# A change to a kernel

A Trainium2 kernel in raw Bass. Each change is traced through the code before it is run; then its result is given, and at the end why.

## The inputs

The reference program's inputs, by name, type and shape:

~~~text
L0_attn_q: float32 [8, 512, 256]
L0_attn_k: float32 [1, 1024, 256]
L0_attn_v: float32 [1, 1024, 256]
L0_attn_scale_factor: float32 [1]
L0_attn_dropout_p: float32 [1]
L0_ffn_Wfc_s: float32 [256, 1024]
L0_ffn_bfc_s: float32 [1024]
L0_ffn_Wproj_s: float32 [1024, 256]
L0_ffn_bproj_s: float32 [256]
L0_ffn_Wr: float32 [256, 8]
L0_ffn_Wfc: float32 [8, 256, 1024]
L0_ffn_bfc: float32 [8, 1024]
L0_ffn_Wproj: float32 [8, 1024, 256]
L0_ffn_bproj: float32 [8, 256]
~~~

## The kernel

This version passes the check below. Parts that the changes do not touch are left out, as marked.

~~~python
from contextlib import ExitStack, contextmanager
import concourse.bass as bass
from concourse import mybir
TOKENS, D = 4096, 256
BATCH, QLEN, KEYS = 8, 512, 1024
HID, EXPERTS, TOP = 1024, 8, 2
P = 128
TILE = 256
SUB = TILE // P
DC = D // P
HC = HID // P
BANKS = 4
SHARED = TOKENS // TILE
BLK_SHIFT = 7
BLOCKS = (TOKENS * TOP + EXPERTS * (P - 1)) // P
FULLS = (BLOCKS - EXPERTS) // 2
HALVES = BLOCKS - 2 * FULLS
ROUTED = FULLS + HALVES
MIXED = 2 * HALVES
CAP = TOKENS + P
SPARE = EXPERTS * CAP
QT = TOKENS // P
KC = KEYS // P
KH = KC // 2
# ... lines 25 to 30 stand in the diff
GATHERS = 4
X_LOADS = ((0, 1), (1, 1), (2, 2), (4, 4), (8, 4), (12, 4))
def is_half(j):
    return j < MIXED and j % 2 == 1
def moe_attention_block(nc, q, k, v, wfc_s, bfc_s, wproj_s, bproj_s, wr, wfc, bfc, wproj, bproj, out):
    f32, f16 = mybir.dt.float32, mybir.dt.float16
    i32, u32 = mybir.dt.int32, mybir.dt.uint32
    ALU = mybir.AluOpType
    ACT = mybir.ActivationFunctionType
    AX = mybir.AxisListType.X
    ds = bass.ds
# ... lines 42 to 44 left out
    v_rows = v.rearrange("b s d -> (b s) d")
    wfc_rows = wfc.rearrange("e c n -> (e c) n")
    wproj_rows = wproj.rearrange("e h n -> (e h) n")
    bfc_rows = bfc.rearrange("e (h p) -> (e h) p", p=P)
# ... lines 49 to 56 stand in the diff
    ctx = ExitStack()
    with ctx:
        def sb(name, shape, dt):
            return ctx.enter_context(nc.sbuf_tensor(name, shape, dt))
        def sem(name):
            return ctx.enter_context(nc.semaphore(name))
        def sem2(name):
            return [sem(name + "_even"), sem(name + "_odd")]
        def sb2(name, shape, dt):
            return [sb(name + str(n), shape, dt) for n in range(2)]
        ident_h = sb("ident_h", [P, P], f16)
        ident_f = sb("ident_f", [P, P], f32)
        before = sb("before", [P, P], f16)
        ones_h = sb("ones_h", [P, P], f16)
        iota_e = sb("iota_e", [P, EXPERTS], f32)
        region = sb("region", [P, EXPERTS], f32)
# ... lines 73 to 79 stand in the diff
        stats = sb("stats", [P, SUB, 6], f32)
        mean_var = sb2("mean_var", [P, SUB, 2], f32)
# ... lines 82 to 88 stand in the diff
        top_v = sb("top_v", [P, SUB, 8], f32)
        top_i = sb("top_i", [P, SUB, 8], u32)
        chosen = sb("chosen", [P, SUB, TOP, EXPERTS], f32)
        mask = sb2("mask", [P, SUB, EXPERTS], f16)
        mask_sum = sb("mask_sum", [P, EXPERTS], f16)
        slot_of = sb("slot_of", [P, SUB, EXPERTS], f32)
        picked = sb("picked", [P, SUB, TOP, EXPERTS], f32)
        pos_i = sb2("pos_i", [P, SUB * TOP], i32)
# ... lines 97 to 105 stand in the diff
        w_shared = sb2("w_shared", [P, 4096], f16)
# ... lines 107 to 113 stand in the diff
        cnt = sb("cnt", [P, EXPERTS], f32)
        cnt_i = sb("cnt_i", [P, EXPERTS], i32)
        blk_i = sb("blk_i", [P, EXPERTS], i32)
        pair_i = sb("pair_i", [P, EXPERTS], i32)
# ... lines 118 to 122 left out
        base = sb("base", [P, 2, EXPERTS], f32)
        base_up = sb("base_up", [P, 2, EXPERTS], f32)
        past = sb("past", [1, ROUTED, EXPERTS], f32)
        past_up = sb("past_up", [1, ROUTED, EXPERTS], f32)
        step_e = sb("step_e", [1, ROUTED], f32)
        step_b = sb("step_b", [1, ROUTED], f32)
        step_r = sb("step_r", [1, ROUTED], f32)
        tab_e = sb("tab_e", [1, ROUTED], i32)
        tab_x = sb("tab_x", [1, ROUTED], i32)
        tab_pad = sb("tab_pad", [1, EXPERTS], i32)
        k_t = sb("k_t", [P, 2 * DC, KEYS], f16)
        v_split = sb("v_split", [P, 2, KC, D], f16)
        scale_b = sb2("scale_b", [P, KEYS], f32)
        prob = sb2("prob", [P, KEYS], f32)
        row_max = sb2("row_max", [P, 1], f32)
        neg_max = sb2("neg_max", [P, 1], f32)
        row_sum = sb2("row_sum", [P, 1], f32)
        inv_sum = sb2("inv_sum", [P, 1], f32)
        p_t = sb2("p_t", [P, 2, KC, P], f16)
        gap_exp = sb("gap_exp", [P, QT], f32)
# ... lines 143 to 149 stand in the diff
        k_split = [t[:, :, :, :].rearrange("p h c n -> p (h c n)").rearrange("p (c n) -> p c n", c=KH) for t in p_t]
        v_stage = y_rows[:, :, :, :].rearrange("p g k d -> p (g k) d")
        ps_h = ctx.enter_context(nc.psum_tensor("ps_h", [P, BANKS * 512], f32))
        ps_v = ctx.enter_context(nc.psum_tensor("ps_v", [P, 1024], f32))
        ps_t = ctx.enter_context(nc.psum_tensor("ps_t", [P, 1024], f32))
        ps_y = [ps_v[:, a * 512:a * 512 + D] for a in range(2)]
        tr16 = ps_t[:, 0:512].bitcast(f16)
        misc = ps_t[:, 512:1024]
        side = [ps_v[:, a * 512:(a + 1) * 512] for a in range(2)]
        side16 = [t.bitcast(f16) for t in side]
# ... lines 160 to 165 left out
        s_const = sem("s_const")
        s_bias_in = sem("s_bias_in")
        s_wr_in = sem("s_wr_in")
        s_bpj_in = sem("s_bpj_in")
        s_x_in = [sem(f"s_x_in{n}") for n in range(len(X_LOADS))]
        s_row_out = sem2("s_row_out")
        s_w_in = sem2("s_w_in")
# ... lines 173 to 179 stand in the diff
        s_bfc_in = sem2("s_bfc_in")
        s_wpj_in = sem2("s_wpj_in")
        s_bpjx_in = sem2("s_bpjx_in")
        s_kv_in = sem2("s_kv_in")
        s_sc_in = sem2("s_sc_in")
        s_gat = [sem(f"s_gat{n}") for n in range(GATHERS)]
# ... lines 186 to 190 left out
        s_w0_in = sem2("s_w0_in")
        s_w0_sc = sem("s_w0_sc")
        s_w0_hi = sem2("s_w0_hi")
        s_w0_lo = sem2("s_w0_lo")
# ... lines 195 to 202 left out
        s_logit = sem("s_logit")
        s_ra = sem("s_ra")
        s_rank = sem("s_rank")
        s_rb = sem("s_rb")
# ... lines 207 to 213 stand in the diff
        s_mm1 = sem("s_mm1")
        s_gelu = sem("s_gelu")
        s_hhi = sem("s_hhi")
        s_hlo = sem("s_hlo")
        s_mm2 = sem("s_mm2")
        s_ev = sem("s_ev")
# ... lines 220 to 224 left out
        s_gate = sem("s_gate")
# ... lines 226 to 231 left out
        s_inv = sem("s_inv")
        s_pt = sem("s_pt")
        s_phi = sem("s_phi")
        s_plo = sem("s_plo")
# ... lines 236 to 243 stand in the diff
            def settle():
                wait_ge(eng, s, at[0])
            def link(ins, wait=False):
                ins.then_inc(s, 1)
                at[0] = at[0] + 1
                if wait:
                    settle()
            return link, settle
        def wait_ge(eng, s, value):
            eng.wait_ge(s, value)
            eng.nop(nofuse=True)
        @contextmanager
        def pairs(eng, first, end):
            with eng.Fori(0, (end - first) // 2) as m:
                yield eng.snap(m * 2 + first)
        def nth(n, par, each=16):
            return (n - par) * (each // 2) + each
        def rows(ap, first, n):
            return ap[ds(first, n), :].rearrange("(a p) d -> p a d", p=P)
        def stored(m):
            return 16 * ((m - 2) // 2)
        def job_of(i):
# ... lines 266 to 271 stand in the diff
            def load_x(n):
                first, count = X_LOADS[n]
                sp.dma_start(acc[:, first * SUB:(first + count) * SUB, :], rows(x_rows, first * TILE, count * TILE)
                             ).then_inc(s_x_in[n], 16)
            def load_job(m):
# ... lines 277 to 282 left out
                if n < EXPERTS:
                    src = wfc_rows[n * D:(n + 1) * D, :].rearrange("(c p) n -> p c n", p=P)
                else:
                    src = wproj_rows[(n - EXPERTS) * HID:(n - EXPERTS + 1) * HID, :].rearrange("(c p) n -> p c n", p=P)
                sp.dma_start(w_stage[par][:, :].rearrange("p (c n) -> p c n", c=DC if n < EXPERTS else HC), src
                             ).then_inc(s_w_in[par], 16)
            def store_job(m):
                n = m - 2
                wait_ge(sp, s_wlo, 2 * m)
                if n < EXPERTS:
                    dst = wpack[n * P:(n + 1) * P, 0:4096]
                else:
                    dst = wpack[(n - EXPERTS) * P:(n - EXPERTS + 1) * P, 4096:8192]
                sp.dma_start(dst, w_split[m % 2][:, :]).then_inc(s_w_out[m % 2], 16)
# ... lines 297 to 301 left out
            def load_scale(b):
# ... lines 303 to 306 left out
                src = key_scale[2 * b:2 * b + 2, :].rearrange("r n -> (r n)")
                sp.dma_start(scale_b[b % 2][:, :], src.partition_broadcast(P)).then_inc(s_sc_in[b % 2], 16)
# ... lines 309 to 314 left out
            load_x(1)
            sp.dma_start(w_stage[1][:, :].rearrange("p (c n) -> p c n", c=HC),
                         wproj_s.rearrange("(c p) n -> p c n", p=P)).then_inc(s_w_in[1], 16)
# ... lines 318 to 323 stand in the diff
            for n in range(2):
                sp.dma_start(prob[n][:, :].rearrange("p (c n) -> p c n", c=KH), rows(k_rows, n * KH * P, KH * P)
                             ).then_inc(s_kv_in[0], 16)
# ... lines 327 to 331 left out
            for i in range(1, NA):
                if i == 1:
                    load_scale(0)
                if i == 2:
                    sp.dma_start(v_stage, rows(v_rows, 0, KEYS)).then_inc(s_kv_in[1], 16)
# ... lines 337 to 347 left out
            for u in range(QT):
                k, phase = u // 3, u % 3
                i = NA + 1 + k
                if phase == 1 and i < SHARED:
# ... lines 352 to 360 left out
                if u == 25:
                    wait_ge(sp, s_table, PAD_ROWS)
                    for e in range(EXPERTS):
                        first_pad = sp.value_load(tab_pad[0:1, e:e + 1], min_val=0, max_val=SPARE - P)
                        sp.dma_start(rows(slots_x, first_pad, P), zeros[:, :, :]).then_inc(s_pad, 16)
            def expert_of(j):
                return sp.value_load(tab_e[0:1, ds(j, 1)], min_val=0, max_val=EXPERTS - 1)
            def load_weights(j, e, dst, first_col, loaded, always):
                def load():
                    sp.dma_start(dst[:, :], wpack[ds(e * P, P), first_col:first_col + 4096]).then_inc(loaded, 16)
# ... lines 371 to 378 left out
            def load_fc(j, par, first=False):
                if not first:
                    wait_ge(sp, s_mm1, BANKS * (R0 + j - 1))
                e = expert_of(j)
                load_weights(j, e, w_fc[par], 0, s_wfc_in[par], first)
                if not first:
                    wait_ge(sp, s_gelu, BANKS * (R0 + j - 1))
                sp.dma_start(b_fc[par][:, :], bfct_d[:, ds(e * HC, HC)]).then_inc(s_bfc_in[par], 16)
            def load_pj(j, par, first=False):
                if not first:
                    wait_ge(sp, s_mm2, 2 * (R0 + j - 1))
                e = expert_of(j)
# ... lines 391 to 416 stand in the diff
            wait_ge(sp, s_table, TABLE)
            load_fc(0, 0, first=True)
            for par in range(2):
                wait_ge(sp, s_scat[par], 32 * SHARED)
            wait_ge(sp, s_pad, 16 * (EXPERTS + SUB))
            load_slots(0, 0, False, first=True)
            load_slots(1, 1, True, first=True)
# ... lines 424 to 457 stand in the diff
            g = nc.gpsimd
            g.memset(ident_h[:, :], 0.0).then_inc(s_iota, 1)
            g.memset(ident_f[:, :], 0.0).then_inc(s_iota, 1)
            g.memset(before[:, :], 1.0).then_inc(s_iota, 1)
            wait_ge(pool, s_iota, 3)
            for t in (ident_h, ident_f):
                g.affine_select(out=t[:, :], in_=t[:, :], compare_op=ALU.not_equal, fill=1.0, base=0,
                                pattern=[[-1, P]], channel_multiplier=1).then_inc(s_const, 1)
            g.affine_select(out=before[:, :], in_=before[:, :], compare_op=ALU.is_gt, fill=0.0, base=0,
                            pattern=[[1, P]], channel_multiplier=-1).then_inc(s_const, 1)
            g.memset(ones_h[:, :], 1.0).then_inc(s_const, 1)
            g.iota(iota_e[:, :], pattern=[[1, EXPERTS]], base=0, channel_multiplier=0,
                   allow_small_or_imprecise_dtypes=True).then_inc(s_const, 1)
            g.iota(region[:, :], pattern=[[CAP, EXPERTS]], base=0, channel_multiplier=0,
                   allow_small_or_imprecise_dtypes=True).then_inc(s_const, 1)
            for t, full_each, half_each in ((step_no, 1, 1), (step_at, TILE, P)):
                g.iota(t[:, 0:FULLS], pattern=[[full_each, FULLS]], base=0, channel_multiplier=0,
                       allow_small_or_imprecise_dtypes=True).then_inc(s_const, 1)
# ... lines 476 to 482 stand in the diff
            def inv_std(i):
                par = i % 2
                wait_ge(pool, s_lna, (i + 1) * LNA)
                g.tensor_tensor(rstd[par][:, :], var_eps[par][:, :], neg_half[:, :], ALU.pow).then_inc(s_rstd, 1)
            def add_bias(i):
# ... lines 488 to 491 left out
                g.tensor_tensor(x, x, b_pj_s[:, :].unsqueeze(1).to_broadcast([P, SUB, D]), ALU.add).then_inc(s_bias, 1)
            def split_w_lo(m, piece):
                par = m % 2
                dst = w_shared[1] if m == 1 else w_split[par]
                if piece == 0:
                    wait_ge(pool, s_whi, m)
                for at in range(piece * 1024, piece * 1024 + 1024, 256):
                    ins = g.tensor_tensor(dst[:, 2048 + at:2304 + at], w_stage[par][:, at:at + 256], dst[:, at:at + 256],
                                          ALU.subtract)
                ins.then_inc(s_wlo, 1)
# ... lines 502 to 507 stand in the diff
                        g.indirect_dma_start(slots_x, bass.IndirectOffsetOnAxis(ap=pos_i[par][:, c:c + 1], axis=0),
                                             x_split[i % 3][:, a, :], None).then_inc(s_scat[par], 16)
            inv_std(0)
            wait_ge(pool, s_w0_hi[1], 1)
            g.tensor_tensor(w_shared[0][:, 2048 + HID:], w_stage[0][:, HID:], w_shared[0][:, HID:2 * HID],
                            ALU.subtract).then_inc(s_w0_lo[1], 1)
# ... lines 514 to 517 left out
            for i in range(1, NA):
# ... lines 519 to 521 left out
                if job_of(i) is not None:
# ... lines 523 to 526 left out
            for u in range(QT):
                k, phase = u // 3, u % 3
                i = NA + 1 + k
                if phase == 1 and i - 1 < SHARED:
                    add_bias(i - 1)
                if phase == 2:
                    if i - 1 < SHARED:
                        scatter(i - 1)
                    if i + 1 < SHARED:
                        inv_std(i + 1)
# ... lines 537 to 554 stand in the diff
                par = m % 2
                act.wait_ge(s_w_in[par], 16 * ((m + par) // 2))
                nc.scalar.mul(w_stage[par][:, :], w_stage[par][:, :], WS).then_inc(s_wsc, 1)
            def split_w_hi(m):
                par = m % 2
                dst = w_shared[1] if m == 1 else w_split[par]
# ... lines 561 to 563 left out
                nc.scalar.copy(dst[:, 0:2048], w_stage[par][:, :]).then_inc(s_whi, 1)
            def gelu(t, par, bias, first=False, n=TILE, banks=range(BANKS)):
                for b in banks:
                    act.wait_ge(s_mm1, BANKS * t + b + 1)
                    if not first:
                        act.wait_ge(s_hlo, BANKS * (t - 1) + b + 1)
                    for half in range(2):
                        hc = 2 * b + half
                        ins = nc.scalar.activation(h32[:, hc, 0:n], ps_h[:, hc * TILE:hc * TILE + n],
                                                   ACT.Gelu_apprx_tanh, bias=bias[:, hc:hc + 1], scale=1.0 / WS)
                    ins.then_inc(s_gelu, 1)
                    if b == 0 and not (isinstance(t, int) and t < 2):
# ... lines 576 to 579 left out
            act.wait_ge(s_const, CONSTS)
# ... lines 581 to 611 left out
            def p_hi(u):
                par = u % 2
                for kk in range(2):
                    act.wait_ge(s_pt, 2 * u + kk + 1)
                    if kk == 0 and u >= 2:
                        act.wait_ge(s_pv, u - 1)
                    nc.scalar.copy(p_t[par][:, 0, 4 * kk:4 * kk + 4, :],
                                   ps_t[:, kk * 512:(kk + 1) * 512].rearrange("p (c n) -> p c n", n=P)).then_inc(s_phi, 1)
            def step2(j, par, half=False):
                act.wait_ge(s_bfc_in[par], nth(j, par))
# ... lines 622 to 624 left out
            for u in range(QT):
# ... lines 626 to 637 left out
                if u == 24:
                    act.wait_ge(s_ra, RA * SHARED)
# ... lines 640 to 652 left out
        def _(dve):
# ... lines 654 to 659 left out
            def copy_xt(i, bank=tr16):
                dve.wait_ge(s_tr, i + 1)
                ve.tensor_copy(x_t[:, i, :, :], bank[:, :].rearrange("p (c n) -> p c n", n=TILE)).then_inc(s_xt, 1)
# ... lines 663 to 701 left out
            def normalize(i):
# ... lines 703 to 706 left out
                for a in range(SUB):
                    ve.tensor_scalar(xn[par][:, a, :], acc[:, i * SUB + a, :], mean_var[par][:, a, 0:1],
                                     rstd[par][:, a:a + 1], ALU.subtract, ALU.mult).then_inc(s_xn, 1)
            def split_x_hi(i):
# ... lines 711 to 715 left out
                ve.tensor_copy(x_split[i % 3][:, :, 0:D], xn[par][:, :, :]).then_inc(s_hl, 1)
            def split_x_lo(i):
                par = i % 2
                wait_ge(dve, s_hl, 2 * i + 1)
                ve.tensor_tensor(x_split[i % 3][:, :, D:ROW], xn[par][:, :, :], x_split[i % 3][:, :, 0:D],
                                 ALU.subtract).then_inc(s_hl, 1)
# ... lines 722 to 747 left out
            def split_h(t, par, n=TILE, banks=range(BANKS)):
                for b in banks:
                    dve.wait_ge(s_hhi, BANKS * t + b + 1)
                    ve.tensor_tensor(h_split[par][:, 1, 2 * b:2 * b + 2, 0:n], h32[:, 2 * b:2 * b + 2, 0:n],
                                     h_split[par][:, 0, 2 * b:2 * b + 2, 0:n], ALU.subtract).then_inc(s_hlo, 1)
            def evict_shared(i, t, part=None):
                dve.wait_ge(s_bias, i + 1)
                for a in range(SUB) if part is None else (part,):
                    u = i * SUB + a
                    dve.wait_ge(s_mm2, 2 * t + a + 1)
                    ve.scalar_tensor_tensor(out=acc[:, u, :], in0=ps_y[a][:, :], scalar=1.0 / WS,
                                            in1=acc[:, u, :], op0=ALU.mult, op1=ALU.add).then_inc(s_ev, 1)
# ... lines 760 to 762 left out
            ve.scalar_tensor_tensor(out=w_shared[0][:, 2048:2048 + HID], in0=w_stage[0][:, 0:HID], scalar=WS,
                                    in1=w_shared[0][:, 0:HID], op0=ALU.mult, op1=ALU.subtract).then_inc(s_w0_lo[0], 1)
            copy_xt(0)
            dve.wait_ge(s_wr_in, 16)
            link, _ = chain(dve, s_wr, 0)
            link(ve.tensor_scalar(wr32[:, :, :], wr32[:, :, :], WS, None, ALU.mult), wait=True)
            link(ve.tensor_copy(wr_s[:, :, 0:EXPERTS], wr32[:, :, :]), wait=True)
# ... lines 770 to 773 left out
            dve.wait_ge(s_const, CONSTS)
# ... lines 775 to 779 left out
            def split_key_lo(h):
                dve.wait_ge(s_kv_hi, 1 + h)
                ve.tensor_tensor(k_split[h][:, :, D:ROW], prob[h][:, :].rearrange("p (c n) -> p c n", c=KH),
                                 k_split[h][:, :, 0:D], ALU.subtract).then_inc(s_kv_lo, 1)
            def split_value_lo():
                dve.wait_ge(s_kv_hi, 3)
                ve.tensor_tensor(v_split[:, 1, :, :], v_stage, v_split[:, 0, :, :], ALU.subtract).then_inc(s_kv_lo, 1)
# ... lines 787 to 806 left out
            def scale_scores(u):
# ... lines 808 to 818 left out
                ve.tensor_scalar(neg_max[par][:, :], row_max[par][:, :], -1.0, None, ALU.mult).then_inc(s_nm, 1)
            def p_lo(u):
# ... lines 821 to 825 left out
                for kk in range(2):
                    dve.wait_ge(s_phi, 2 * u + kk + 1)
                    ve.tensor_tensor(p_t[par][:, 1, 4 * kk:4 * kk + 4, :],
                                     ps_t[:, kk * 512:(kk + 1) * 512].rearrange("p (c n) -> p c n", n=P),
                                     p_t[par][:, 0, 4 * kk:4 * kk + 4, :], ALU.subtract).then_inc(s_plo, 1)
            def finish(u):
# ... lines 832 to 835 left out
                ve.scalar_tensor_tensor(out=acc[:, u, :], in0=ps_y[par][:, :], scalar=inv_sum[par][:, 0:1],
                                        in1=acc[:, u, :], op0=ALU.mult, op1=ALU.add).then_inc(s_fin, 1)
# ... lines 838 to 844 left out
            glink, _ = chain(dve, s_gate, 0)
# ... lines 846 to 852 left out
            def tables(u):
                if u == 23:
                    dve.wait_ge(s_count, 1)
                    link(ve.tensor_copy(cnt[:, :], cn_ps), wait=True)
                    link(ve.tensor_tensor(tab_pad[:, :], cnt[0:1, :], region[0:1, :], ALU.add))
                    link(ve.tensor_scalar(cnt_i[:, :], cnt[:, :], float(P - 1), None, ALU.add), wait=True)
                    link(ve.tensor_scalar(pair_i[:, :], cnt_i[:, :], BLK_SHIFT + 1, None, ALU.arith_shift_right))
                    link(ve.tensor_scalar(blk_i[:, :], cnt_i[:, :], BLK_SHIFT, None, ALU.arith_shift_right), wait=True)
                    link(ve.tensor_copy(pair[:, :], pair_i[:, :]))
                    link(ve.tensor_copy(blk[:, :], blk_i[:, :]))
                if u == 24:
                    settle()
                    link(ve.tensor_tensor_scan(full_end, one_row[:, :], pair[:, :], 0.0, ALU.mult, ALU.add), wait=True)
                    link(ve.tensor_scalar(full_end, full_end, float(FULLS), None, ALU.min), wait=True)
                    link(ve.tensor_tensor(full[:, :], full_end, ends[:, 0, 0:EXPERTS], ALU.subtract))
                if u == 25:
                    settle()
                    link(ve.scalar_tensor_tensor(out=odd[:, :], in0=full[:, :], scalar=-2.0, in1=blk[:, :],
                                                 op0=ALU.mult, op1=ALU.add))
                    link(ve.scalar_tensor_tensor(out=half_from[:, :], in0=full[:, :], scalar=float(TILE), in1=region[:, :],
                                                 op0=ALU.mult, op1=ALU.add), wait=True)
                    link(ve.tensor_tensor_scan(half_end, one_row[:, :], odd[:, :], 0.0, ALU.mult, ALU.add))
                if u == 26:
                    settle()
                    for kind, lo, hi in kinds:
                        each = [1, hi - lo, EXPERTS]
                        link(ve.tensor_tensor(past[:, lo:hi, :], step_no[:, lo:hi].unsqueeze(2).to_broadcast(each),
                                              ends[0:1, kind, 1:].unsqueeze(1).to_broadcast(each), ALU.is_ge))
                    link(ve.scalar_tensor_tensor(out=base[:, 0, :], in0=ends[:, 0, 0:EXPERTS], scalar=-float(TILE),
                                                 in1=region[:, :], op0=ALU.mult, op1=ALU.add))
                    link(ve.scalar_tensor_tensor(out=base[:, 1, :], in0=ends[:, 1, 0:EXPERTS], scalar=-float(P),
                                                 in1=half_from[:, :], op0=ALU.mult, op1=ALU.add))
                    settle()
                    link(ve.tensor_reduce(step_e[:, :], past[:, :, :], AX, ALU.add))
                    link(ve.tensor_copy(step_b[:, 0:FULLS], step_at[:, 0:FULLS]))
                    link(ve.tensor_scalar(step_b[:, FULLS:], step_at[:, FULLS:], base[0:1, 1, 0:1], None, ALU.add))
                    link(ve.memset(base_up[:, :, EXPERTS - 1:], float(SPARE)))
                    link(ve.tensor_tensor(base_up[:, :, 0:EXPERTS - 1], base[:, :, 1:], base[:, :, 0:EXPERTS - 1], ALU.subtract))
                if u == 27:
                    settle()
                    in_order(tab_e, step_e, EXPERTS - 1)
                    for kind, lo, hi in kinds:
                        link(ve.tensor_tensor(past_up[:, lo:hi, :], past[:, lo:hi, :],
                                              base_up[0:1, kind, :].unsqueeze(1).to_broadcast([1, hi - lo, EXPERTS]), ALU.mult))
                    settle()
                    link(ve.tensor_reduce(step_r[:, :], past_up[:, :, :], AX, ALU.add), wait=True)
                    link(ve.tensor_tensor(step_r[:, :], step_r[:, :], step_b[:, :], ALU.add), wait=True)
                    in_order(tab_x, step_r, SPARE)
                if u == 28:
                    dve.wait_ge(s_gexp, 1)
# ... lines 903 to 913 stand in the diff
            for u in range(QT):
                k, phase = u // 3, u % 3
                i = NA + 1 + k
# ... lines 917 to 919 left out
                if phase == 0 and i < SHARED:
                    front_b(norm=i)
                if phase == 1 and i < SHARED:
                    front_b(split=i)
                if u + 2 < QT:
                    scale_scores(u + 2)
                if phase == 0 and i - 1 < SHARED:
                    front_a(route=i - 1, bank=side[u % 2])
                if phase == 1 and i - 1 < SHARED:
                    front_b(route=i - 1, bank=side[u % 2])
                if phase == 2 and i < SHARED:
                    copy_xt(i, bank=side16[u % 2])
                if phase == 2 and i + 1 < SHARED:
# ... lines 933 to 935 left out
                if u == 31:
                    split_h(R0, 0, banks=(0, 1))
                tables(u)
            finish(QT - 2)
            copy_slots(1, 1, n=P)
# ... lines 941 to 958 stand in the diff
            body2(1, 1, this=True)
            body2(2, 0, prev=True, following=True)
            with pairs(dve, 3, MIXED - 1) as j:
# ... lines 962 to 1000 stand in the diff
                if i == NA:
# ... lines 1002 to 1011 stand in the diff
        def _(pe):
            mm = nc.tensor.matmul
            TERMS = ((0, 0), (0, 1), (1, 0))
            def transpose_rows(src, subs=SUB, out=tr16):
                for hl in range(2):
                    for c in range(DC):
                        for a in range(subs):
                            n = (hl * DC + c) * TILE + a * P
                            o = hl * D + c * P
                            ins = nc.tensor.transpose(out[:, n:n + P], src[:, a, o:o + P], ident_h[:, :])
                return ins
            def tr1(i):
# ... lines 1024 to 1028 left out
                transpose_rows(x_split[i % 3]).then_inc(s_tr, 1)
            def tr1_side(i, u):
                pe.wait_ge(s_hl, 2 * i + 2)
                pe.wait_ge(s_fin, u - 1)
                transpose_rows(x_split[i % 3], out=side16[u % 2]).then_inc(s_tr, 1)
            def tr2_first(u):
                pe.wait_ge(s_xs_in[0], 16)
                pe.wait_ge(s_xt, SHARED)
                pe.wait_ge(s_fin, u - 1)
                transpose_rows(x_split[0], out=side16[u % 2]).then_inc(s_tr2, 1)
            def tr2(j, par, half=False, first=False):
                pe.wait_ge(s_xs_in[par], nth(j, par))
                if first:
                    pe.wait_ge(s_plo, 2 * QT)
                else:
                    pe.wait_ge(s_xt2, j)
                transpose_rows(x_split[par], 1 if half else SUB).then_inc(s_tr2, 1)
            def router(i, bank=misc):
                pe.wait_ge(s_xt, i + 1)
                if 0 < i < NA:
                    pe.wait_ge(s_rb, RB * (i - 1) + 2)
# ... lines 1050 to 1054 left out
            def rank(i, bank=misc):
                par = i % 2
                pe.wait_ge(s_ra, (i + 1) * RA)
                if i:
                    pe.wait_ge(s_rb, (i - 1) * RB + 3)
# ... lines 1060 to 1066 left out
            def up_banks(t, x, w, banks, cols=TILE):
                wv = w[:, :].rearrange("p (h c n) -> p h c n", h=2, c=DC)
                for b in banks:
                    if isinstance(t, int) and t == R0:
                        pe.wait_ge(s_mul, QT - 1 + b // 2)
# ... lines 1072 to 1084 left out
            def down(t, par, w, subs=range(SUB), each=1):
                pe.wait_ge(s_hlo, BANKS * (t + 1))
                wv = w[:, :].rearrange("p (h c n) -> p h c n", h=2, c=HC)
                for a in subs:
                    if isinstance(t, int) and t == R0:
                        pe.wait_ge(s_fin, QT - 1 + a)
                    elif not (isinstance(t, int) and t == 0):
                        pe.wait_ge(s_ev, 2 * (t - 1) + a + 1)
# ... lines 1093 to 1099 left out
            pe.wait_ge(s_const, CONSTS)
# ... lines 1101 to 1146 left out
            def transpose_probs(u):
                pe.wait_ge(s_exp, u + 1)
                if u == 0:
                    pe.wait_ge(s_xt, NA + 1)
                    pe.wait_ge(s_rb, (NA - 1) * RB + 2)
                for kk in range(2):
                    if u:
                        pe.wait_ge(s_plo, 2 * (u - 1) + kk + 1)
# ... lines 1155 to 1157 left out
            def side_read(u):
                k, phase = u // 3, u % 3
                i = NA + 1 + k
                if phase == 0 and i - 1 < SHARED:
                    pe.wait_ge(s_ra, (i - 1) * RA + 1)
                if phase == 1 and i - 1 < SHARED:
                    pe.wait_ge(s_rb, (i - 1) * RB + 2)
# ... lines 1165 to 1170 left out
            def side_work(u):
# ... lines 1172 to 1174 left out
                if phase < 2 and i - 1 < SHARED:
                    if u < 2:
                        pe.wait_ge(s_ev, 2 * NA)
# ... lines 1178 to 1185 left out
                if u == 23:
                    pe.wait_ge(s_fin, u - 1)
                    pe.wait_ge(s_rb, (SHARED - 1) * RB + 3)
# ... lines 1189 to 1191 left out
            def values(u):
                par = u % 2
                if u < 2:
                    pe.wait_ge(s_kv_lo, 3)
                    pe.wait_ge(s_ev, 2 * NA)
# ... lines 1197 to 1200 left out
                for kk in range(2):
                    pe.wait_ge(s_plo, 2 * u + kk + 1)
# ... lines 1203 to 1208 left out
            def up2(j, par, half=False, banks=range(BANKS)):
                pe.wait_ge(s_xt2, j + 1)
                pe.wait_ge(s_wfc_in[par], nth(j, par))
                up_banks(R0 + j, x_t[:, par, :, :], w_fc[par], banks, cols=P if half else TILE)
            def down2(j, par, half=False):
                pe.wait_ge(s_wpj_in[par], nth(j, par))
# ... lines 1215 to 1231 left out
            def body2(j, par, prev=False, this=False, following=False):
                up2(j, par, this)
                tr2(j + 1, 1 - par, following)
                down2(j - 1, 1 - par, prev)
# ... lines 1236 to 1275 left out
~~~

## The check

Each version is built for the chip and then run in the instruction-level simulator with its race detector on. The run must end, and the outputs must be finite and agree with the reference within bounds. A version can fail by a data race, a semaphore race, a deadlock, NaN or inf, wrong values, a read of memory that it has not written, or a refusal by the build. The simulator fills memory that was never written with NaN and refuses most reads of bytes that still belong to an earlier tile.

## Change 1, to the kernel above

~~~diff
--- before.py
+++ after.py
@@ -25,6 +25,7 @@
 WS = 256.0
 EPS = 1e-5
 ROW = 2 * D
+ROWX = ROW + 4
 NA = 8
 R0 = NA
 S3 = NA + ROUTED
@@ -49,8 +50,9 @@
     bfc_s_rows = bfc_s.rearrange("(h p) -> h p", p=P)
     def dram(name, shape, dt):
         return nc.dram_tensor(name, shape, dt, kind="Internal").ap()
-    slots_x = dram("slots_x", (SPARE + TILE, ROW), f16)
-    slots_y = dram("slots_y", (BLOCKS * P, D), f32)
+    slots_x = dram("slots_x", (SPARE + TILE, ROWX), f16)
+    tokens_y = dram("tokens_y", (TOP * TOKENS + TOP, D), f32)
+    bias_e = dram("bias_e", (EXPERTS, D + 1), f32)
     key_scale = dram("key_scale", (SHARED, SUB * D), f32)
     wpack = dram("wpack", (EXPERTS * P, 4 * 2048), f16)
     bfct_d = dram("bfct_d", (P, EXPERTS * HC), f32)
@@ -73,7 +75,8 @@
         step_no = sb("step_no", [1, ROUTED], f32)
         step_at = sb("step_at", [1, ROUTED], f32)
         neg_half = sb("neg_half", [P, SUB], f32)
-        zeros = sb("zeros", [P, 1, ROW], f16)
+        zeros = sb("zeros", [P, 1, ROWX], f16)
+        token_2 = sb("token_2", [P, QT], f32)
         one_row = sb("one_row", [P, EXPERTS], f32)
         acc = sb("acc", [P, QT, D], f32)
         x_t = sb("x_t", [P, SHARED, 2 * DC, TILE], f16)
@@ -82,7 +85,7 @@
         var_eps = sb2("var_eps", [P, SUB], f32)
         rstd = sb2("rstd", [P, SUB], f32)
         xn = sb2("xn", [P, SUB, D], f32)
-        x_split = [sb(f"x_split{n}", [P, SUB, ROW], f16) for n in range(3)]
+        x_split = [sb(f"x_split{n}", [P, SUB, ROWX], f16) for n in range(3)]
         wr32 = sb("wr32", [P, DC, EXPERTS], f32)
         wr_s = sb("wr_s", [P, DC, 2 * EXPERTS], f16)
         logits = sb("logits", [P, SUB, EXPERTS], f32)
@@ -97,9 +100,6 @@
         pos_all = sb("pos_all", [P, QT * TOP], f32)
         exp_all = sb("exp_all", [P, QT * TOP], f32)
         half_from = sb("half_from", [P, EXPERTS], f32)
-        half_shift = sb("half_shift", [P, EXPERTS], f32)
-        shift_t = sb("shift_t", [P, QT * TOP], f32)
-        y_row_all = sb("y_row_all", [P, QT * TOP], i32)
         gap_all = sb("gap_all", [P, QT], f32)
         w_stage = sb2("w_stage", [P, 2048], f32)
         w_split = sb2("w_split", [P, 4096], f16)
@@ -107,7 +107,9 @@
         b_rows = sb("b_rows", [EXPERTS * HC + HC, P], f32)
         b_t = sb("b_t", [P, EXPERTS * HC + HC], f32)
         b_fc = sb2("b_fc", [P, HC], f32)
-        b_pj = sb2("b_pj", [P, D], f32)
+        b_pj = sb2("b_pj", [P, D + 1], f32)
+        tail = sb2("tail", [P, SUB, 2], f32)
+        to_i = sb2("to_i", [P, SUB], i32)
         b_pj_s = sb("b_pj_s", [P, D], f32)
         h32 = sb("h32", [P, HC, TILE], f32)
         h_split = sb2("h_split", [P, 2, HC, TILE], f16)
@@ -143,7 +145,6 @@
         gap_den = sb("gap_den", [P, QT], f32)
         gates = sb("gates", [P, QT, TOP], f32)
         y_rows = sb("y_rows", [P, GATHERS, TOP, D], f32)
-        match_e, past_e = [t[:, 0:QT * TOP * EXPERTS].rearrange("p (t e) -> p t e", e=EXPERTS) for t in scale_b]
         y_sb = [t[:, 0:SUB * D].rearrange("p (a d) -> p a d", a=SUB) for t in prob]
         w_fc = w_split
         w_pj = [t[:, :].bitcast(f16) for t in w_stage]
@@ -173,7 +174,7 @@
         s_w_out = sem2("s_w_out")
         s_bt_out = sem("s_bt_out")
         s_scat = sem2("s_scat")
-        s_y_out = sem2("s_y_out")
+        s_y_out = sem("s_y_out")
         s_pad = sem("s_pad")
         s_xs_in = sem2("s_xs_in")
         s_wfc_in = sem2("s_wfc_in")
@@ -207,7 +208,10 @@
         s_msum0 = sem("s_msum0")
         s_count = sem("s_count")
         s_table = sem("s_table")
-        s_y_rows = sem("s_y_rows")
+        s_tail = sem("s_tail")
+        s_to = sem("s_to")
+        s_row_tail = sem("s_row_tail")
+        s_bias_e = sem("s_bias_e")
         s_wsc = sem("s_wsc")
         s_whi = sem("s_whi")
         s_wlo = sem("s_wlo")
@@ -236,8 +240,8 @@
         s_pv = sem("s_pv")
         s_gated = sem("s_gated")
         s_fin = sem("s_fin")
-        LNA, RA, RB, TABLE, Y_ROWS = 5, 9, 6, 32, 9
-        CONSTS = 14
+        LNA, RA, RB, TABLE = 5, 9, 6, 32
+        CONSTS = 16
         PAD_ROWS, STEP_E = 2, TABLE - 7
         def chain(eng, s, start):
             at = [start]
@@ -266,6 +270,12 @@
             return 2 + i // 2 if i % 2 == 1 and i < NA else None
         JOB_B = 2 + NA // 2
         JOBS = 2 + 2 * EXPERTS
+        LATE = list(range(NA * SUB, QT)) + list(range(NA * SUB))
+        PER = QT // (SHARED - NA)
+        def scattered(j, par, mixed):
+            if mixed:
+                return j * 24 + par * 8
+            return j * 32 - 16 * HALVES
         block = ctx.enter_context(nc.Block())
         @block.sync
         def _(sp):
@@ -318,6 +328,9 @@
             sp.dma_start(b_pj_s[:, :], bproj_s.partition_broadcast(P)).then_inc(s_bpj_in, 16)
             load_x(2)
             wait_ge(sp, s_const, CONSTS)
+            sp.dma_start(bias_e[:, 0:D], bproj).then_inc(s_bias_e, 16)
+            sp.dma_start(bias_e[:, D:D + 1].rearrange("e o -> o e"), iota_e[0:1, :], allow_slow_non_contiguous=True
+                         ).then_inc(s_bias_e, 16)
             for a in range(SUB):
                 sp.dma_start(rows(slots_x, SPARE + a * P, P), zeros[:, :, :]).then_inc(s_pad, 16)
             store_row(0)
@@ -391,26 +404,20 @@
                 load_weights(j, e, w_pj[par], 4096, s_wpj_in[par], first)
                 if not first:
                     wait_ge(sp, s_ev, 2 * (R0 + j - 1))
-                sp.dma_start(b_pj[par][:, :], bproj[ds(e, 1), :].rearrange("e n -> (e n)").partition_broadcast(P)
+                if first:
+                    wait_ge(sp, s_bias_e, 32)
+                sp.dma_start(b_pj[par][:, :], bias_e[ds(e, 1), :].rearrange("e n -> (e n)").partition_broadcast(P)
                              ).then_inc(s_bpjx_in[par], 16)
             def load_slots(j, par, half, first=False):
                 if not first:
                     wait_ge(sp, s_tr2, j - 1)
+                    wait_ge(sp, s_tail, j - 1)
                 r = sp.value_load(tab_x[0:1, ds(j, 1)], min_val=0, max_val=SPARE)
                 if half:
                     src, dst = rows(slots_x, r, P), x_split[par][:, 0:1, :]
                 else:
                     src, dst = rows(slots_x, r, TILE), x_split[par][:, :, :]
                 sp.dma_start(dst, src).then_inc(s_xs_in[par], 16)
-            def store_slots(j, par, half, mixed):
-                wait_ge(sp, s_ev, 2 * (R0 + j) + 2)
-                if half:
-                    dst, src = rows(slots_y, (j - 1) * (P // 2) + FULLS * TILE, P), y_sb[par][:, 0:1, :]
-                elif mixed:
-                    dst, src = rows(slots_y, j * (TILE // 2), TILE), y_sb[par][:, :, :]
-                else:
-                    dst, src = rows(slots_y, (j - HALVES) * TILE, TILE), y_sb[par][:, :, :]
-                sp.dma_start(dst, src).then_inc(s_y_out[par], 16)
             for par in range(2):
                 wait_ge(sp, s_w_out[par], 16 * EXPERTS)
             wait_ge(sp, s_bt_out, 16)
@@ -424,34 +431,49 @@
             load_fc(1, 1, first=True)
             load_pj(0, 0, first=True)
             load_slots(2, 0, is_half(2))
-            def body2(j, par, slots=None, out=None):
+            def body2(j, par, slots=None):
                 if j is not LAST:
                     load_fc(j + 1, 1 - par)
                 if slots is not None:
                     load_slots(j + 2, par, *slots)
                 load_pj(j, par, first=isinstance(j, int) and j == 1)
-                if out is not None:
-                    store_slots(j - 2, par, *out)
             LAST = ROUTED - 1
             body2(1, 1, slots=(is_half(3),))
-            body2(2, 0, slots=(is_half(4),), out=(is_half(0), True))
+            body2(2, 0, slots=(is_half(4),))
             with pairs(sp, 3, MIXED - 3) as j:
-                body2(j, 1, slots=(True,), out=(True, True))
-                body2(j + 1, 0, slots=(False,), out=(False, True))
+                body2(j, 1, slots=(True,))
+                body2(j + 1, 0, slots=(False,))
             for j in range(MIXED - 3, MIXED + 2):
-                body2(j, j % 2, slots=(is_half(j + 2),), out=(is_half(j - 2), j - 2 < MIXED))
+                body2(j, j % 2, slots=(is_half(j + 2),))
             with pairs(sp, MIXED + 2, ROUTED - 2) as j:
-                body2(j, 0, slots=(False,), out=(False, False))
-                body2(j + 1, 1, slots=(False,), out=(False, False))
-            body2(ROUTED - 2, 0, out=(False, False))
-            body2(LAST, 1, out=(False, False))
-            store_slots(ROUTED - 2, 0, False, False)
-            store_slots(ROUTED - 1, 1, False, False)
-            for u in range(QT):
-                wait_ge(sp, s_gated, 2 * u + 2)
-                if u >= NA * SUB:
-                    wait_ge(sp, s_ev, 2 * S3 + u - NA * SUB + 1)
+                body2(j, 0, slots=(False,))
+                body2(j + 1, 1, slots=(False,))
+            body2(ROUTED - 2, 0)
+            body2(LAST, 1)
+            def load_y(p):
+                u, n = LATE[p], p % GATHERS
+                if p >= GATHERS:
+                    wait_ge(sp, s_gated, 2 * (p - GATHERS) + 2)
+                sp.dma_start(y_rows[:, n, :, :],
+                             tokens_y[u * P * TOP:(u + 1) * P * TOP, :].rearrange("(p k) d -> p k d", k=TOP)
+                             ).then_inc(s_gat[n], 16)
+            def store_out(u):
                 sp.dma_start(out_rows[u * P:(u + 1) * P, :], acc[:, u, :]).then_inc(s_out, 16)
+            wait_ge(sp, s_y_out, scattered(ROUTED, 0, False))
+            for p in range(GATHERS):
+                load_y(p)
+            for g in range(SHARED - NA):
+                for p in range(g * PER, (g + 1) * PER):
+                    if p + GATHERS < QT:
+                        load_y(p + GATHERS)
+                    if LATE[p] < NA * SUB:
+                        wait_ge(sp, s_gated, 2 * p + 2)
+                        store_out(LATE[p])
+                for a in range(SUB):
+                    u = (NA + g) * SUB + a
+                    wait_ge(sp, s_gated, 2 * LATE.index(u) + 2)
+                    wait_ge(sp, s_ev, 2 * (S3 + g) + a + 1)
+                    store_out(u)
             wait_ge(sp, s_out, 16 * QT)
         @block.gpsimd
         def _(pool):
@@ -476,7 +498,10 @@
                 g.iota(t[:, FULLS:], pattern=[[half_each, HALVES]], base=0, channel_multiplier=0,
                        allow_small_or_imprecise_dtypes=True).then_inc(s_const, 1)
             g.memset(neg_half[:, :], -0.5).then_inc(s_const, 1)
-            g.memset(zeros[:, :, :], 0.0).then_inc(s_const, 1)
+            g.memset(zeros[:, :, 0:ROW], 0.0).then_inc(s_const, 1)
+            g.memset(zeros[:, 0, ROW:].bitcast(f32), float(TOP * TOKENS)).then_inc(s_const, 1)
+            g.iota(token_2[:, :], pattern=[[TOP * P, QT]], base=0, channel_multiplier=TOP,
+                   allow_small_or_imprecise_dtypes=True).then_inc(s_const, 1)
             g.memset(one_row[:, :], 1.0).then_inc(s_const, 1)
             g.memset(ends[:, :, :], 0.0).then_inc(s_const, 1)
             wait_ge(pool, s_const, CONSTS)
@@ -502,6 +527,11 @@
             def scatter(i):
                 par = i % 2
                 wait_ge(pool, s_rb, (i + 1) * RB)
+                for a in range(SUB):
+                    end = x_split[i % 3][:, a, ROW:].bitcast(f32)
+                    g.tensor_copy(end[:, 0:1], exp_all[:, (i * SUB + a) * TOP:(i * SUB + a) * TOP + 1]).then_inc(s_row_tail, 1)
+                    g.tensor_copy(end[:, 1:2], token_2[:, i * SUB + a:i * SUB + a + 1]).then_inc(s_row_tail, 1)
+                wait_ge(pool, s_row_tail, 2 * SUB * (i + 1))
                 for a in range(SUB):
                     for kk in range(TOP):
                         c = a * TOP + kk
@@ -537,18 +567,22 @@
                 if u % 2 == 0 and JOB_B < JOB_B + u // 2 <= JOBS:
                     split_w_lo(JOB_B + u // 2 - 1, 0)
                     split_w_lo(JOB_B + u // 2 - 1, 1)
-            wait_ge(pool, s_y_rows, Y_ROWS)
-            for par in range(2):
-                wait_ge(pool, s_y_out[par], 16 * (ROUTED // 2))
-            for u in range(QT):
-                n = u % GATHERS
-                if u >= GATHERS:
-                    wait_ge(pool, s_gated, 2 * (u - GATHERS) + 2)
-                for kk in range(TOP):
-                    c = u * TOP + kk
-                    g.indirect_dma_start(y_rows[:, n, kk, :], None, slots_y,
-                                         bass.IndirectOffsetOnAxis(ap=y_row_all[:, c:c + 1], axis=0)
-                                         ).then_inc(s_gat[n], 16)
+            def scatter_y(j, par, mixed=False, first=False):
+                wait_ge(pool, s_to, j + 1)
+                wait_ge(pool, s_ev, 2 * (R0 + j) + 2)
+                for a in range(1 if mixed and par else SUB):
+                    if not first or a:
+                        wait_ge(pool, s_y_out, scattered(j, par, mixed) + 16 * a)
+                    g.indirect_dma_start(tokens_y, bass.IndirectOffsetOnAxis(ap=to_i[par][:, a:a + 1], axis=0),
+                                         y_sb[par][:, a, :], None).then_inc(s_y_out, 16)
+            scatter_y(0, 0, True, first=True)
+            scatter_y(1, 1, True)
+            with pairs(pool, 2, MIXED) as j:
+                scatter_y(j, 0, True)
+                scatter_y(j + 1, 1, True)
+            with pairs(pool, MIXED, ROUTED) as j:
+                scatter_y(j, 0)
+                scatter_y(j + 1, 1)
         @block.scalar
         def _(act):
             def scale_w(m):
@@ -903,11 +937,17 @@
                     glink(ve.tensor_scalar(gap_den[:, :], gap_exp[:, :], 1.0, None, ALU.add), wait=True)
                     glink(ve.reciprocal(gates[:, :, 0], gap_den[:, :]), wait=True)
                     glink(ve.tensor_tensor(gates[:, :, 1], gap_exp[:, :], gates[:, :, 0], ALU.mult))
+            def keep_tail(par, subs=SUB):
+                ve.tensor_copy(tail[par][:, 0:subs, :], x_split[par][:, 0:subs, ROW:].bitcast(f32)).then_inc(s_tail, 1)
             def copy_first(bank):
                 dve.wait_ge(s_tr2, 1)
                 ve.tensor_copy(x_t[:, 0, :, :], bank[:, :].rearrange("p (c n) -> p c n", n=TILE)).then_inc(s_xt2, 1)
+                keep_tail(0)
             def copy_slots(j, par, n=TILE):
                 dve.wait_ge(s_tr2, j + 1)
+                if not (isinstance(j, int) and j < 2):
+                    dve.wait_ge(s_to, j - 1)
+                keep_tail(par, n // P)
                 dve.wait_ge(s_mm1, BANKS * (R0 + j - 1))
                 ve.tensor_copy(x_t[:, par, :, 0:n], tr16[:, :].rearrange("p (c n) -> p c n", n=TILE)[:, :, 0:n]
                                ).then_inc(s_xt2, 1)
@@ -941,18 +981,24 @@
             finish(QT - 1)
             split_h(R0, 0, banks=(2, 3))
             def evict(t, par, bias, subs=SUB, first=False):
-                if not first:
-                    dve.wait_ge(s_y_out[par], (t - R0 - par) * 8)
                 for a in range(subs):
                     dve.wait_ge(s_mm2, 2 * t + a + 3 - subs)
                     ve.scalar_tensor_tensor(out=y_sb[par][:, a, :], in0=ps_y[a][:, :], scalar=1.0 / WS,
-                                            in1=bias[:, :], op0=ALU.mult, op1=ALU.add).then_inc(s_ev, SUB // subs)
+                                            in1=bias[:, 0:D], op0=ALU.mult, op1=ALU.add).then_inc(s_ev, SUB // subs)
+            def rows_of(j, par, half=False, mixed=False):
+                subs = 1 if half else SUB
+                dve.wait_ge(s_bpjx_in[par], nth(j, par))
+                dve.wait_ge(s_tail, j + 1)
+                if not (isinstance(j, int) and j < 2):
+                    dve.wait_ge(s_y_out, scattered(j - 1, 1 - par, mixed))
+                ve.scalar_tensor_tensor(out=to_i[par][:, 0:subs], in0=tail[par][:, 0:subs, 0], scalar=b_pj[par][:, D:D + 1],
+                                        in1=tail[par][:, 0:subs, 1], op0=ALU.not_equal, op1=ALU.add).then_inc(s_to, 1)
             def evict2(j, par, half=False):
-                dve.wait_ge(s_bpjx_in[par], nth(j, par))
                 evict(R0 + j, par, b_pj[par], 1 if half else SUB, first=isinstance(j, int) and j < 2)
-            def body2(j, par, prev=False, this=False, following=False):
+            def body2(j, par, prev=False, this=False, following=False, mixed=True):
                 n = P if this else TILE
                 split_h(R0 + j, par, n, banks=(0, 1, 2))
+                rows_of(j - 1, 1 - par, prev, mixed)
                 copy_slots(j + 1, 1 - par, n=P if following else TILE)
                 split_h(R0 + j, par, n, banks=(3,))
                 evict2(j - 1, 1 - par, prev)
@@ -962,39 +1008,26 @@
                 body2(j, 1, this=True)
                 body2(j + 1, 0, prev=True, following=True)
             body2(MIXED - 1, 1, this=True)
-            link, _ = chain(dve, s_y_rows, 0)
-            every = [P, QT * TOP, EXPERTS]
-            link(ve.tensor_tensor(half_shift[:, :], base[:, 0, :], base[:, 1, :], ALU.subtract))
-            link(ve.tensor_tensor(match_e[:, :, :], exp_all[:, :].unsqueeze(2).to_broadcast(every),
-                                  iota_e[:, :].unsqueeze(1).to_broadcast(every), ALU.is_equal))
-            link(ve.tensor_tensor(past_e[:, :, :], pos_all[:, :].unsqueeze(2).to_broadcast(every),
-                                  half_from[:, :].unsqueeze(1).to_broadcast(every), ALU.is_ge), wait=True)
-            link(ve.tensor_scalar(half_shift[:, :], half_shift[:, :], float(FULLS * TILE), None, ALU.add), wait=True)
-            link(ve.tensor_tensor(past_e[:, :, :], past_e[:, :, :], half_shift[:, :].unsqueeze(1).to_broadcast(every),
-                                  ALU.mult))
             body2(MIXED, 0, prev=True)
-            dve.wait_ge(s_y_rows, 5)
-            link(ve.tensor_tensor(past_e[:, :, :], past_e[:, :, :], base[:, 0, :].unsqueeze(1).to_broadcast(every),
-                                  ALU.subtract), wait=True)
-            link(ve.tensor_tensor(match_e[:, :, :], match_e[:, :, :], past_e[:, :, :], ALU.mult), wait=True)
-            link(ve.tensor_reduce(shift_t[:, :], match_e[:, :, :], AX, ALU.add), wait=True)
-            link(ve.tensor_tensor(y_row_all[:, :], pos_all[:, :], shift_t[:, :], ALU.add))
-            with pairs(dve, MIXED + 1, ROUTED - 1) as j:
-                body2(j, 1)
-                body2(j + 1, 0)
+            body2(MIXED + 1, 1)
+            body2(MIXED + 2, 0)
+            with pairs(dve, MIXED + 3, ROUTED - 1) as j:
+                body2(j, 1, mixed=False)
+                body2(j + 1, 0, mixed=False)
             split_h(R0 + ROUTED - 1, 1)
+            rows_of(ROUTED - 2, 0)
+            rows_of(ROUTED - 1, 1)
             evict2(ROUTED - 2, 0)
-            def add_routed(u):
-                n = u % GATHERS
-                dve.wait_ge(s_gat[n], 32 * (u // GATHERS + 1))
-                if u == 0:
+            def add_routed(p):
+                u, n = LATE[p], p % GATHERS
+                dve.wait_ge(s_gat[n], 16 * (p // GATHERS + 1))
+                if p == 0:
                     dve.wait_ge(s_gate, 3)
                 for kk in range(TOP):
                     if kk:
-                        dve.wait_ge(s_gated, 2 * u + 1)
+                        dve.wait_ge(s_gated, 2 * p + 1)
                     ve.scalar_tensor_tensor(out=acc[:, u, :], in0=y_rows[:, n, kk, :], scalar=gates[:, u, kk:kk + 1],
                                             in1=acc[:, u, :], op0=ALU.mult, op1=ALU.add).then_inc(s_gated, 1)
-            per = QT // (SHARED - NA)
             for i in range(NA, SHARED):
                 t = S3 + i - NA
                 split_h(t, i % 2)
@@ -1002,10 +1035,10 @@
                     evict2(ROUTED - 1, 1)
                 else:
                     evict_shared(i - 1, t - 1)
-                    for u in range((i - NA - 1) * per, (i - NA) * per):
-                        add_routed(u)
-            for u in range(QT - per, QT):
-                add_routed(u)
+                    for p in range((i - NA - 1) * PER, (i - NA) * PER):
+                        add_routed(p)
+            for p in range(QT - PER, QT):
+                add_routed(p)
             dve.wait_ge(s_gated, 2 * QT)
             evict_shared(SHARED - 1, S3 + SHARED - 1 - NA)
         @block.tensor
~~~

### Trace

1. Hunks in order.
- `ROWX = ROW + 4` is 516. `slots_x`, `zeros` and `x_split` widen to it. `slots_y` gives way to `tokens_y` (8194 rows), and `bias_e` (8, 257) is new.
- `token_2`, `tail`, `to_i` and a wider `b_pj` come in. `half_shift`, `shift_t`, `y_row_all`, `match_e` and `past_e` go.
- `s_y_out` becomes one semaphore. `s_tail`, `s_to`, `s_row_tail` and `s_bias_e` are new, and `CONSTS` is 16.
- `LATE`, `PER` and `scattered` are added.
- SP: fills `bias_e`, drops `store_slots`, adds `load_y` and a new store order.
- Pool: new constants, tail copies in `scatter`, and `scatter_y` in place of the gathers.
- DVE: `keep_tail`, `rows_of`, new waits, and `add_routed(p)` on `LATE[p]`.

2. Constants. `s_const` counts 2 + 1 + 1 + 1 + 1 + 4 + 1 = 11 through `neg_half`. Two for `zeros`, then `token_2`, `one_row` and `ends` make 16, which matches. `zeros` is written on 0:512 and 512:516, so no byte of it is NaN. SP waits for `CONSTS` before reading `iota_e` into `bias_e`. `load_pj(0, ...)` waits `s_bias_e` 32, the total of both DMAs.

3. Is the destination row right? `token_2` is 2*(128u + p), at most 8190. `to_i` adds 1 when the first-choice expert differs from the expert in `b_pj[:, D]`. Choice k of token t therefore goes to row 2t + k, and `load_y` reads `(p k) d` from `u * P * TOP`, the same rows. A pad gives 1 + 8192 = 8193, inside 8194, and row 8193 is never read. Repeated pad rows within one scatter keep one writer's data, as the Trainium skill's DMA page says, which does no harm here. Every real slot belongs to one step, so rows 0..8191 are all written.

4. Legality of the new operands. The tail starts at byte 1024 and the row stride is 1032 bytes, both multiples of 4, so the f32 view is aligned. Pool touches only SBUF in its copies. `scalar_tensor_tensor` takes a [P,1] f32 scalar. Per-partition space shrinks, because the removed tables (32 + 256 + 256 bytes) exceed the additions.

5. Pool `scatter`. It makes four copies per tile and waits `2 * SUB * (i + 1)` = 4(i+1), which is exact. The writer of `exp_all` is left out. If it counts in `s_ra`, the rank matmul waits for that before `s_rb` can complete. If it counts in `s_rb`, the full `(i + 1) * RB` is waited. The wait that frees `x_split[i % 3]` lies in unseen lines and is left open.

6. `scattered` by numbers. BLOCKS = 71, FULLS = 31, HALVES = 9, ROUTED = 40, MIXED = 18.
- Mixed jobs: j=1 gives 24+8 = 32, j=2 gives 48, j=17 gives 416, j=18 gives 432.
- Full jobs: j=18 gives 576-144 = 432, which agrees, and j=40 gives 1136. The sum 9*32 + 9*16 + 22*32 is also 1136.
Each scatter waits for the exact total before it, so only one DMA is ever in flight on `s_y_out`, and no foreign increment can meet a wait.

7. `rows_of` and its buffers.
- `body2(3)` calls `rows_of(2, 0)`, which waits 32: job 0 has left `to_i[0]` and `y_sb[0]`.
- `body2(20)` uses mixed=True and waits `scattered(18, 0)` = 432, which is right. `body2(21)` uses the full form with j=19 and gets 464, also right.
- The pairs run 21..38, and jobs 38 and 39 follow by hand.
The wait removed from `evict` is covered, since `rows_of(j)` precedes `evict2(j)` on DVE.

8. `tail` reuse. `copy_slots(J)` waits `s_to` J-1, so job J-2 has been read. `load_slots(m)` waits `s_tail` m-1, so the tail of job m-2 has been kept. `keep_tail` runs after `s_tr2`, which PE raises only after `s_xs_in`. This is covered.

9. Does the earlier `s_bpjx_in` wait close a cycle? `rows_of(39)` needs `load_pj(39)`, which needs `s_mm2` and `s_ev` at 2*(8+38) = 92, that is job 37 evicted. `body2(38)` does that beforehand. For j=1, `load_pj(0)` needs only first-load conditions. There is no cycle.

10. The final adds. `LATE` starts 16, 17, 18, 19, and PER is 4. At i=8 DVE runs `evict2(39)`. At i=9 it runs `split_h`, then `evict_shared(8)`, which writes `acc[:, 16, :]` and `acc[:, 17, :]`. Then comes `add_routed(0)` with u = 16, whose `in1=acc[:, u, :]` reads what `evict_shared` just wrote. Which wait orders the two?
- `s_gat[0]` ≥ 16 comes from `load_y(0)`, which waits only `s_y_out` 1136.
- That count depends on `s_ev` 96, from `evict2(39)`, before `evict_shared(8)`.
- `s_gate` 3 dates from the attention phase.
- `s_mm2` comes from PE and depends on no completion of this evict.
Nothing waits for `s_ev` of t = S3. The old order added u = 0..3 here and reached 16 only at i=13, after many `s_gated` waits on DVE itself.

11. Can program order stand in for it? The Trainium skill's Vector engine page says the DRAIN does not make a same-engine read-after-write safe. It also says one intervening op removes the stale read measured on the chip, and `evict` of `acc` 17 does intervene. That is a timing observation and no ordering edge. This kernel's own style waits even across distance: the removed `dve.wait_ge(s_y_rows, 5)` stood after a whole `body2`, and `s_gated, 2 * QT` still stands before the last `evict_shared`. A detector that goes by semaphores sees an unordered pair.

12. The same fault the other way. `add_routed(3)` ends by writing `acc` 19, raising `s_gated` to 8. At i=10 `evict_shared(9)` reads `acc` 19. In between, `split_h` waits `s_hhi`; the printed `gelu` wait leans on `s_hlo` of the preceding tile, issued before the add. No printed DVE wait reaches `s_gated` 8. This is a second unordered pair.

13. SP tail. `load_y(p + 4)` waits `s_gated` 2p+2, and `add_routed` waits 16*(p//4 + 1) on its own slot, so the counts match. Stores of u ≥ 16 wait both `s_gated` and `s_ev`. No deadlock shows.

14. Weighing. Row arithmetic, counts and buffer reuse hold. The reordering through `LATE` puts the add on `acc` 16 directly behind the evict of `acc` 16 with no semaphore, on every schedule. Values would probably still come out right, so the first thing expected is a race report on `acc` between two DVE instructions.

Verdict before the run: it fails with a data race (chance of passing: 12 in 100).

### Result

The version failed with a data race.

~~~text
RaceCondition: Single-core race (core 0)
READ(acc) without proper synchronization with prior op WRITE(acc) which is DVE instruction #1080, but this READ is only synchronized with DVE instructions through #1075.
Prior Instruction I-5901 : DVE TensorScalarPtr wait:S[s_mm2]>=97 out=[dt.float32@acc_set+4096:[[8192, 128], [1, 256]]] in=[dt.float32@ps_v_set:[[1024, 128], [1, 256]], 0.00390625, dt.float32@acc_set+4096:[[8192, 128], [1, 256]]] op0=AluOpType.mult reverse0=False op1=AluOpType.add reverse1=False apply_transpose=False is_tensor_scalar_addr=False is_scalar_tensor_tensor=True is_tensor_tensor_scan=False negate_second_output=False  update:S[s_ev]++1
Current Instruction I-5906 : DVE TensorScalarPtr wait:S[s_gate]>=3 out=[dt.float32@acc_set+4096:[[8192, 128], [1, 256]]] in=[dt.float32@y_rows_set:[[2048, 128], [1, 256]], dt.float32@gates_set+32:[[64, 128], [1, 1]], dt.float32@acc_set+4096:[[8192, 128], [1, 256]]] op0=AluOpType.mult reverse0=False op1=AluOpType.add reverse1=False apply_transpose=False is_tensor_scalar_addr=False is_scalar_tensor_tensor=True is_tensor_tensor_scan=False negate_second_output=False  update:S[s_gated]++1
~~~

## Trying a fix

Step 10 found it: I-5901 is `evict_shared(8)` writing `acc` 16 (offset 4096, `s_mm2` 97), and I-5906 is `add_routed(0)`, covered only through #1075. A repair can supply an `s_ev` wait before the adds and, for step 12's reverse pair, an `s_gated` wait before later evicts.

~~~diff
--- before.py
+++ after.py
@@ -1035,5 +1035,8 @@
                     evict2(ROUTED - 1, 1)
                 else:
+                    if i > NA + 1:
+                        dve.wait_ge(s_gated, 2 * PER * (i - NA - 1))
                     evict_shared(i - 1, t - 1)
+                    dve.wait_ge(s_ev, 2 * t)
                     for p in range((i - NA - 1) * PER, (i - NA) * PER):
                         add_routed(p)
~~~

At i=9, t is 49, so `s_ev` 98 covers both evicts of tile 8 before `add_routed(0)`. At i=10, `s_gated` 8 covers the four adds before `evict_shared(9)` touches `acc` 18 and 19. Both counts come from DVE instructions already issued, so neither wait can deadlock. The last evict already waits for 64. What remains is a fault in the SP stores or the values that the race hid, which the traced counts make unlikely. Chance of passing: 88 in 100.

The patched version passed the check.

The run confirms that the named pair on `acc` is ordered; it was not run on a chip. The patch cures the fault but adds more order than needed. By the counts, `s_ev` 98 at i = 9 and `s_gated` 8 at i = 10 would do. The later repeats wait for evicts or adds that no unordered pair there needs. Neither wait was tested alone, so step 12's pair is not proven.

## Why change 1 failed

The rule: issue order on DVE does not make a read-after-write safe, as the Vector engine page says, and for the race detector a wait or an explicit drain must cover the writer's completion. Before the change u = 16 was reached at i = 13, after `s_gated` waits that cover the evict. The page also measured that one intervening DVE op removes the stale read, and the evict of u = 17 intervenes, so harm on a chip is unclear.

The trace in hindsight. The forecast was right, and step 10 decided it.

Three phrases are too wide.
- Step 10, "Nothing waits for `s_ev` of t = S3": `store_out` of u = 16 and 17 stands behind waits for 97 and 98, and the printed wait in `down` gives the same at t = 49. What is missing is such a wait on DVE before the add.
- Step 12, "No printed DVE wait reaches `s_gated` 8": `add_routed(4)` waits 9 and the end waits 64, both after `evict_shared(9)`.
- Step 14, "directly behind the evict of `acc` 16": the evict of 17 stands between, as step 11 says.

Step 12's second pair is likely, for u = 19 alone: `add_routed(3)` waits 7, which covers u = 18. It was not run by itself, and the lines that raise `s_hhi` are left out. The patched version orders it at i = 10. Step 5 left the `x_split` release open on unseen lines.

To carry over. When a change reorders which rows a later accumulation visits, recheck every same-engine write to the shared buffer that a later instruction reads, whichever of the two steps comes first. For each pair, find a semaphore wait or an explicit drain that implies the earlier instruction's completion.
